# A change to a kernel

A Trainium2 kernel in Tile. Each change is traced through the code before it is run; then its result is given, and at the end why.

## The inputs

The reference program's inputs, by name, type and shape:

~~~text
x: float32 [4096, 512]
adj: int32 [4096, 4096]
L0_gnn_WQ: float32 [512, 512]
L0_gnn_WK: float32 [512, 512]
L0_gnn_WV: float32 [512, 512]
L0_gnn_we: float32 [1, 64]
L0_gnn_be: float32 [1]
L1_gnn_W_self: float32 [512, 512]
L1_gnn_b_self: float32 [512]
L1_gnn_W_nb: float32 [512, 512]
L1_gnn_b_nb: float32 [512]
L1_gnn_W_comb: float32 [1024, 512]
L1_gnn_b_comb: float32 [512]
~~~

## The kernel

This version passes the check below. Parts that the changes do not touch are left out, as marked.

~~~python
from contextlib import ExitStack
import concourse.bass as bass
import concourse.tile as tile
from concourse import mybir
from concourse.bass import ds, ts
from concourse.masks import make_identity
from concourse._compat import with_exitstack
F32 = mybir.dt.float32
BF16 = mybir.dt.bfloat16
I32 = mybir.dt.int32
AF = mybir.ActivationFunctionType
ALU = mybir.AluOpType
AX = mybir.AxisListType
PSUM = bass.MemoryType.PSUM
DRAM = bass.MemoryType.DRAM
P = 128
D = 512
NC = D // P
H = 8
HD = D // H
# ... lines 21 to 23 left out
TIE = -(2.0**-25)
def layernorm(nc, pool, x, xn, n):
    st = pool.tile([P, n, 6], F32, tag="ln_st", name="ln_st")
# ... lines 27 to 69 left out
):
    nc = tc.nc
    N = x.shape[0]
    KT = N // P
    TB = 4
# ... lines 75 to 81 left out
    QCH = 1024
    dram = ctx.enter_context(tc.tile_pool(name="dram", bufs=1, space=DRAM))
# ... lines 84 to 94 left out
    with ExitStack() as l0:
# ... lines 96 to 99 left out
        with ExitStack() as pa:
            wp = pa.enter_context(tc.tile_pool(name="w", bufs=1))
            ap = pa.enter_context(tc.tile_pool(name="a", bufs=2))
            pst = pa.enter_context(tc.tile_pool(name="pst", bufs=2, space=PSUM))
            psm = pa.enter_context(tc.tile_pool(name="psm", bufs=4, space=PSUM))
# ... lines 105 to 126 left out
            for b in range(NB):
# ... lines 128 to 140 left out
                for w_s, isq in ((wq_s, True), (wk_s, False)):
                    for e in range(NC):
                        pm = psm.tile([P, TB * P], F32, tag="pm", name="pm")
# ... lines 144 to 166 left out
                for t in range(TB):
                    pm = psm.tile([P, H, HD], F32, tag="pm", name="pv")
# ... lines 169 to 176 left out
                    for g in range(2):
                        dst = vS[:, b * TB + t] if g == 0 else vst[:, t]
# ... lines 179 to 196 left out
        with ExitStack() as pb:
            bp = pb.enter_context(tc.tile_pool(name="b", bufs=2))
            b3 = pb.enter_context(tc.tile_pool(name="b3", bufs=3))
# ... lines 200 to 202 left out
            def load_tile(g, qt):
# ... lines 204 to 208 left out
                for j in range(N // QCH):
                    at = b3.tile([P, QCH], I32, tag="adj", name="adj")
# ... lines 211 to 228 left out
            def compare(u, s, hf):
                S, m = u["S"][s], u["m"][s]
# ... lines 231 to 235 left out
            def scores(u, j):
                g, qt, pr = u["at"]
# ... lines 238 to 256 left out
            def rowmax(u, hf):
                for s in range(2):
                    S, m = u["S"][s], u["m"][s]
# ... lines 260 to 283 left out
            def values(u, k, hT):
                g, qt, pr = u["at"]
                s, gi = divmod(k, NG)
                if gi == 0:
                    u["av"] = ps_a.tile([P, 3 * HD], F32, tag="av", name="av")
                for i in range(G8):
                    kt = gi * G8 + i
                    nc.tensor.matmul(
                        u["av"],
                        hT[:, i, :],
                        vS[:, kt, 2 * pr + s].rearrange("p t d -> p (t d)"),
                        start=(kt == 0),
                        stop=(kt == KT - 1),
                    )
                if gi == NG - 1:
                    nc.vector.tensor_reduce(
                        u["o"][:, ts(2 * pr + s, HD)],
                        u["av"].rearrange("p (t d) -> p d t", t=3),
                        AX.X,
                        ALU.add,
                    )
                    if pr == 1 and s == 1:
                        xo = bp.tile([P, 2 * P], F32, tag="xo", name="xo")
                        nc.vector.scalar_tensor_tensor(
                            xo, u["o"], 1.0 / H, u["xg"], ALU.mult, ALU.add
                        )
                        nc.gpsimd.dma_start(x1_d[ts(qt, P), ts(g, 2 * P)], xo)
            tiles = [(g, qt) for g in range(2) for qt in range(KT)]
# ... lines 312 to 314 left out
            for ti in range(len(tiles) + 1):
                for pr in range(2):
                    u = None
                    if ti < len(tiles):
# ... lines 319 to 324 left out
                        u = {
                            "at": (g, qt, pr), "qT": qT, "xg": xg, "am": am, "o": o,
                            "S": [b3.tile([P, N], F32, tag="S", name="S") for _ in range(2)],
# ... lines 328 to 347 left out
                    if prev is not None:
                        values(prev, NK - 1, hT)
                        pg, pqt, ppr = prev["at"]
# ... lines 351 to 364 left out
    with ExitStack() as l1:
        rp = l1.enter_context(tc.tile_pool(name="l1res", bufs=1))
# ... lines 367 to 371 left out
        R = rp.tile([P, KT, D], F32, tag="R", name="R")
        with ExitStack() as pf:
            fp = pf.enter_context(tc.tile_pool(name="fold", bufs=1))
            pst = pf.enter_context(tc.tile_pool(name="pst1", bufs=2, space=PSUM))
            psm = pf.enter_context(tc.tile_pool(name="psm1", bufs=4, space=PSUM))
            wS = fp.tile([P, NC, D], F32, tag="wS", name="wS")
            wN = fp.tile([P, NC, D], F32, tag="wN", name="wN")
            bb = fp.tile([P, D], F32, tag="bb", name="bb")
            nc.sync.dma_start(bb, bcomb.rearrange("(o d) -> o d", o=1).to_broadcast([P, D]))
            with tc.tile_pool(name="foldtmp", bufs=1) as ft:
                for k, (wT, bias, dst) in enumerate(((wselfT, bself, wS), (wnbT, bnb, wN))):
                    wt = ft.tile([P, NC, D], F32, tag="wt", name="wt")
                    nc.sync.dma_start(wt, wT.rearrange("(c p) f -> p c f", p=P))
                    wc = ft.tile([P, NC, D], F32, tag="wc", name="wc")
# ... lines 386 to 391 left out
                    for i in range(NC):
                        pm = psm.tile([P, D], F32, tag="pm", name="pmw")
# ... lines 394 to 399 left out
                    pm = psm.tile([P, D], F32, tag="pm", name="pmb")
# ... lines 401 to 406 left out
            for qt in range(KT):
# ... lines 408 to 416 left out
                pg = psm.tile([P, D], F32, tag="pm", name="pg")
                pr_ = psm.tile([P, D], F32, tag="pm", name="pr")
# ... lines 419 to 424 left out
                nc.vector.tensor_tensor(R[:, qt, :], pr_, bb, ALU.add)
        with ExitStack() as pc:
            cp = pc.enter_context(tc.tile_pool(name="c", bufs=3))
            psc = pc.enter_context(tc.tile_pool(name="psc", bufs=2, space=PSUM))
            for qt in range(KT):
                mT = cp.tile([P, KT, P], BF16, tag="mT1", name="mT1")
                nc.sync.dma_start(mT, mT_d[qt])
                x1 = cp.tile([P, D], F32, tag="x1", name="x1")
                nc.sync.dma_start(x1, x1_d[ts(qt, P), :])
# ... lines 434 to 441 left out
                nc.vector.scalar_tensor_tensor(
                    y, pa_, rdeg[:, qt : qt + 1], R[:, qt, :], ALU.mult, ALU.add
                )
                nc.vector.scalar_tensor_tensor(y, y, 0.0, x1, ALU.max, ALU.add)
# ... lines 446 to 448 left out
LIST = 24
LEV = 4
BINS = 32
META = 64
M_PEN = LIST
M_DEG = 2 * LIST
M_LN = M_DEG + 1
M_RD = M_LN + 2
# ... lines 457 to 465 stand in the diff
def stats_of(nc, pool, x, mv):
    st = pool.tile([P, 6], F32, tag="st_s", name="st_s")
    nc.vector.bn_stats(st, x)
    nc.vector.bn_aggr(mv, st)
def newton(nc, pool, v, r, n, steps):
    c = pool.tile([P, n], F32, tag="nw_c", name="nw_c")
    for _ in range(steps):
        nc.vector.tensor_tensor(c, r, r, ALU.mult)
        nc.vector.tensor_tensor(c, c, v, ALU.mult)
        nc.vector.tensor_scalar(c, c, -0.5, 1.5, ALU.mult, ALU.add)
        nc.vector.tensor_tensor(r, r, c, ALU.mult)
@with_exitstack
def sparse_path(
    ctx, tc, x, adj, wqT, wkT, wvT, we, be, wselfT, bself, wnbT, bnb, wcomb, bcomb, out
):
    nc = tc.nc
    N = x.shape[0]
    KT = N // P
# ... lines 484 to 494 stand in the diff
    identb = cp.tile([P, P], BF16, tag="sidb", name="sidb")
    beb = cp.tile([P, 1], F32, tag="sbe", name="sbe")
    hio = cp.tile([P, H], F32, tag="hio", name="hio")
    nc.gpsimd.iota(hio, [[1, H]], base=0, channel_multiplier=0, allow_small_or_imprecise_dtypes=True)
    ones = cp.tile([P, P], F32, tag="s1", name="s1")
# ... lines 500 to 506 left out
    perm = cp.tile([P, KT], I32, tag="perm", name="perm")
    sidx = cp.tile([P, KT, LIST], I32, tag="sidx", name="sidx")
    smeta = cp.tile([P, KT, 8], F32, tag="smeta", name="smeta")
    cnts = cp.tile([P, KT], F32, tag="cnts", name="cnts")
    bb = cp.tile([P, D], F32, tag="sbb", name="sbb")
    wp = ctx.enter_context(tc.tile_pool(name="sw", bufs=1))
    EARLY_V = list(range(1, KT - 1, 2))
    late_v = [t for t in range(KT) if t not in EARLY_V]
    RING = 3
    room = wp.tile([P, KT * D], F32, tag="hT_R", name="hTall")
    def hT(t):
        k = RING + late_v0.index(t) if t in late_v0 else EARLY_V.index(t) % RING
        return room[:, ts(k, D)].rearrange("p (c q) -> p c q", q=P)
    late_v0 = list(late_v)
    spare = room[:, (RING + len(late_v)) * D :]
    ws = {}
    def load_w(name, w, tag):
# ... lines 524 to 530 stand in the diff
    with ExitStack() as pa:
        pa.enter_context(tc.manual_schedule())
        lp = pa.enter_context(tc.tile_pool(name="sl", bufs=1))
        li = pa.enter_context(ExitStack())
        ap = li.enter_context(tc.tile_pool(name="sa", bufs=2))
        l3 = pa.enter_context(ExitStack())
        a3 = l3.enter_context(tc.tile_pool(name="sa3", bufs=4))
        pst = pa.enter_context(tc.tile_pool(name="spst", bufs=2, space=PSUM))
        psm = pa.enter_context(tc.tile_pool(name="spsm", bufs=4, space=PSUM))
        psw = pa.enter_context(tc.tile_pool(name="spsw", bufs=2, space=PSUM))
        XB = 4
        st = [dict() for _ in range(KT)]
# ... lines 543 to 546 left out
        def load_adj(t):
            halves = []
            for j in range(2):
                k = (2 * t + j) % 7
                if k < 4:
                    at = a3.tile([P, N // 2], I32, tag="adjt", name="adjt")
                else:
                    at = spare[:, ts(k - 4, N // 2)].bitcast(I32)
                nc.sync.dma_start(at, adj[ts(t, P), ts(j, N // 2)])
                halves.append(at)
            st[t]["adj"] = halves
        def no_self(t):
            j, c = divmod(t * P, N // 2)
            blk = st[t]["adj"][j][:, c : c + P]
            st[t]["own"] = ap.tile([P, P], I32, tag="own", name="own", bufs=3)
# ... lines 562 to 573 left out
        nc.scalar.dma_start(web, we.to_broadcast([P, HD]))
# ... lines 575 to 582 left out
        for s in range(NPL):
            nc.vector.tensor_scalar(planes[:, s, :], ident, float(2 ** (s + 8)), None, ALU.mult)
# ... lines 585 to 593 left out
        zero = lp.tile([P, D], F32, tag="s0", name="s0")
        nc.gpsimd.memset(zero, 0.0)
        top = lp.tile([P, KT, LIST], F32, tag="top", name="top")
        degs = lp.tile([P, KT, 2], F32, tag="degs", name="degs")
        selfs = lp.tile([P, KT], F32, tag="selfs", name="selfs")
        slot0 = lp.tile([P, KT], F32, tag="slot0", name="slot0")
        tri = lp.tile([P, P], BF16, tag="tri", name="tri")
        onesb = lp.tile([P, P], BF16, tag="onesb", name="onesb")
        binv = lp.tile([P, BINS, KT], F32, tag="binv", name="binv")
# ... lines 603 to 610 stand in the diff
            nc.gpsimd.iota(
                slot0, [[P, KT]], base=-N, channel_multiplier=1,
                allow_small_or_imprecise_dtypes=True,
            )
            nc.gpsimd.memset(tri, 1.0)
# ... lines 616 to 630 left out
        def masks(t, j):
            mk = ap.tile([P, N // 2], BF16, tag="mkt", name="mkt", bufs=4)
# ... lines 633 to 636 left out
            st[t].setdefault("mk", []).append(mk)
        def of_self(t):
            junk = ap.tile([P, P], BF16, tag="junk", name="junk", bufs=1)
            nc.scalar.activation(
                junk, st[t]["own"], AF.Sigmoid, bias=sgb, scale=400.0,
# ... lines 642 to 653 left out
        def stats(t):
# ... lines 655 to 659 left out
        def deviations(t):
# ... lines 661 to 663 left out
            g = ap.tile([P, XB], I32, tag="rs_h", name="rs_h")
            nc.vector.tensor_scalar(g, v.bitcast(I32), 1, None, ALU.logical_shift_right)
            rs = meta[:, t : t + XB, M_LN]
            nc.vector.tensor_scalar(rs.bitcast(I32), g, -1.0, float(MAGIC), ALU.mult, ALU.add)
            newton(nc, ap, v, rs, XB, 3)
            nc.vector.scalar_tensor_tensor(
                meta[:, t : t + XB, M_LN + 1], mv[:, :, 0], -1.0, rs, ALU.mult, ALU.mult
            )
        def norm(t):
            hn = ap.tile([P, D], F32, tag="hn", name="hn")
            nc.scalar.activation(
                hn, st[t]["x"], AF.Relu, bias=meta[:, t, M_LN + 1 : M_LN + 2],
                scale=meta[:, t, M_LN : M_LN + 1],
            )
            st[t]["hn"] = hn
        def turned(t):
            pt = pst.tile([P, NC, P], F32, tag="pt", name="pt")
            for c in range(NC):
                nc.tensor.transpose(pt[:, c, :], st[t]["hn"][:, ts(c, P)], ident)
            st[t]["pt"] = pt
        def turned_copy(t):
            nc.scalar.copy(hT(t), st[t]["pt"])
        def keys(t):
            st[t]["pk"] = psm.tile([P, D], F32, tag="pm", name="pk")
            project(st[t]["pk"], hT(t), ws["wk"])
        def keys_out(t):
            ks = ap.tile([P, D], F32, tag="ks", name="ks")
            nc.vector.scalar_tensor_tensor(
                ks.rearrange("p (h d) -> p h d", h=H),
# ... lines 693 to 699 stand in the diff
            return pv
# ... lines 701 to 707 stand in the diff
            nc.gpsimd.dma_start(W_d[ts(t, P), :], ww)
        def top24(dst, src, w1, w2):
            nc.vector.max(dst[:, 0:8], src)
            nc.vector.match_replace(w1, dst[:, 0:8], src, 0.0)
            nc.vector.max(dst[:, 8:16], w1)
            nc.vector.match_replace(w2, dst[:, 8:16], w1, 0.0)
            nc.vector.max(dst[:, 16:24], w2)
# ... lines 715 to 719 left out
        NBM = 8
        def decode(t0, n):
            W = n * LIST
            src = top[:, t0 : t0 + n, :].rearrange("p t l -> p (t l)")
            nc.vector.tensor_reduce(flag_col(), top[:, t0 : t0 + n, LIST - 1], AX.X, ALU.max)
            wi = lp.tile([P, NBM * LIST], I32, tag="d_wi", name="d_wi")[:, :W]
            nc.vector.tensor_copy(wi, src)
            ji = lp.tile([P, NBM * LIST], I32, tag="d_ji", name="d_ji")[:, :W]
            nc.vector.tensor_scalar(ji, wi, SEG - 1, None, ALU.bitwise_and)
            jf = lp.tile([P, NBM * LIST], F32, tag="d_jf", name="d_jf")[:, :W]
            nc.vector.tensor_scalar(jf, ji, float(1 - 127 * SEG), None, ALU.add)
            nc.vector.tensor_scalar(wi, wi, 8, None, ALU.logical_shift_right)
            wf = lp.tile([P, NBM * LIST], F32, tag="d_wf", name="d_wf")[:, :W]
            nc.vector.tensor_copy(wf, wi)
            cand = lp.tile([P, NBM, LEV, LIST], F32, tag="d_cand", name="d_cand")[:, :n]
            pb = lp.tile([P, NBM * LIST], I32, tag="d_pb", name="d_pb")[:, :W]
            yield
            for l in range(LEV):
                nc.vector.tensor_scalar(pb, wf.bitcast(I32), 0x7F800000, None, ALU.bitwise_and)
# ... lines 739 to 750 left out
            lf = lp.tile([P, NBM, LIST], F32, tag="d_lf", name="d_lf")[:, :n]
            w1 = lp.tile([P, LEV * LIST], F32, tag="d_w1", name="d_w1")
            w2 = lp.tile([P, LEV * LIST], F32, tag="d_w2", name="d_w2")
# ... lines 754 to 759 left out
            mt = meta[:, t0 : t0 + n, :]
            nc.vector.tensor_reduce(
                mt[:, :, M_DEG], cand.rearrange("p t l k -> p t (l k)"), AX.X, ALU.add
            )
            yield
            z = lp.tile([P, NBM, LIST], F32, tag="d_z", name="d_z")[:, :n]
            nc.vector.tensor_scalar(z, lf, 0.0, float(N + 1), ALU.is_le, ALU.mult)
            nc.vector.scalar_tensor_tensor(
                mt[:, :, 1:LIST], lf[:, :, 0 : LIST - 1], -1.0, z[:, :, 0 : LIST - 1],
                ALU.add, ALU.add,
            )
            rd = mt[:, :, M_RD]
            sf = selfs[:, t0 : t0 + n]
            nc.vector.tensor_tensor(rd, mt[:, :, M_DEG], sf, ALU.add)
            nc.vector.tensor_scalar(rd, rd, 1.0, None, ALU.max)
            nc.vector.reciprocal(rd, rd)
            nc.vector.tensor_tensor(mt[:, :, M_RD + 1], rd, sf, ALU.mult)
            yield
            yield
            nc.gpsimd.tensor_tensor(mt[:, :, 0], slot0[:, t0 : t0 + n], sf, ALU.mult)
            nc.gpsimd.tensor_scalar(mt[:, :, 0], mt[:, :, 0], float(N), None, ALU.add)
            pen = mt[:, :, M_PEN : M_PEN + LIST]
# ... lines 782 to 788 stand in the diff
                step(t, *args)
        for t in range(XB):
            stats(t)
        deviations(0)
        norm(0)
        turned(0)
        for t in range(XB, 2 * XB - 1):
            stats(t)
        decoding = None
        def decode_some(n):
            for _ in range(n):
                next(decoding, None)
        FROM_X = KT // 2
        for t in range(KT):
# ... lines 803 to 809 stand in the diff
            on(masks, t, 0)
            on(turned_copy, t)
            on(masks, t, 1)
            on(of_self, t)
            on(norm, t + 1)
            on(keys_out, t - 1)
            if t - 1 in EARLY_V:
                values_out(t - 1, st[t - 1]["pv"], ap, nc.gpsimd)
            on(words_out, t - 2)
            on(pack, t - 1)
            on(keys, t)
            if t in EARLY_V:
                st[t]["pv"] = values(t, psm)
            on(turned, t + 1)
# ... lines 824 to 827 left out
            on(words_top, t - 2)
            on(stats, t + 2 * XB - 1)
            if t % XB == 0 and t + XB < KT:
                deviations(t + XB)
            if t - 1 in BATCHES[1:]:
                if decoding:
                    decode_some(99)
                k = BATCHES.index(t - 1)
                decoding = decode(BATCHES[k - 1], BATCHES[k] - BATCHES[k - 1])
            if decoding:
                decode_some(2 if t < 28 else 4)
        load_w("wq", wqT, "w_a")
# ... lines 840 to 846 stand in the diff
            nc.sync.dma_start(b, bias.rearrange("(c p) -> p c", p=P))
        l3.close()
        fo = pa.enter_context(tc.tile_pool(name="sfo", bufs=3))
        def more_values(n):
            for t in late_v[:n]:
                values_out(t, values(t, psm), fo, nc.scalar)
            del late_v[:n]
# ... lines 854 to 858 left out
        rank = rk.tile([P, KT], I32, tag="rank", name="rank")
        nc.vector.tensor_scalar(rank, degc, float(BINS - 1), None, ALU.min)
        nc.vector.tensor_copy(degc, rank)
        oh = rk.tile([P, BINS, KT], BF16, tag="r_oh", name="r_oh")
        nc.vector.tensor_tensor(
            oh, degc.unsqueeze(1).to_broadcast([P, BINS, KT]), binv, ALU.is_equal
# ... lines 865 to 869 left out
        pts = [psm.tile([P, HF], F32, tag="pm", name="r_pt") for k in range(2)]
        for k in range(2):
            nc.tensor.matmul(pts[k], onesb, ohf[:, ts(k, HF)], start=True, stop=True)
            nc.scalar.copy(tot[:, ts(k, HF)], pts[k])
        pps = [psm.tile([P, HF], F32, tag="pm", name="r_pp") for k in range(2)]
# ... lines 875 to 903 left out
        nc.vector.tensor_tensor(
            ohr, rf[:, 1, :].unsqueeze(2).to_broadcast([P, KT, KT]),
            pio[:, 0:KT].unsqueeze(1).to_broadcast([P, KT, KT]), ALU.is_equal,
        )
        nc.vector.tensor_tensor(
            ohp[:, 0:HK, :], rf[:, 0, 0:HK].unsqueeze(2).to_broadcast([P, HK, P]),
            pio.unsqueeze(1).to_broadcast([P, HK, P]), ALU.is_equal,
# ... lines 911 to 913 left out
        nc.vector.tensor_tensor(
            tk[:, :, 1, :], ohr, pio[:, 0:KT].unsqueeze(2).to_broadcast([P, KT, KT]), ALU.mult
        )
        pp = psm.tile([P, 2, KT], F32, tag="pm", name="r_pm")
# ... lines 918 to 927 left out
        nc.vector.tensor_copy(p0, pp[:, 0, :])
        nc.vector.scalar_tensor_tensor(perm, pp[:, 1, :], float(P), p0, ALU.mult, ALU.add)
    with ExitStack() as pb:
        gp = pb.enter_context(tc.tile_pool(name="sg", bufs=4))
        bp = pb.enter_context(tc.tile_pool(name="sb", bufs=2))
# ... lines 933 to 944 stand in the diff
                nc.gpsimd.memset(gap, 0.0)
            new = nc.gpsimd.indirect_dma_start(
                out=dst, out_offset=bass.IndirectOffsetOnAxis(ap=perm[:, r : r + 1], axis=0),
                in_=src, in_offset=None,
            )
            for old in puts:
                tc.declare_no_dep(new.ins, old.ins, reason="disjoint rows")
            puts.append(new)
            last[0] = new
        puts, last = [], [None]
        gap = cp.tile([P, 1], F32, tag="gap", name="gap")
        def transposed(src):
            pt = pst.tile([P, NC, P], F32, tag="tr", name="tr")
            for c in range(NC):
                nc.tensor.transpose(pt[:, c, :], src[:, ts(c, P)], ident)
# ... lines 960 to 967 stand in the diff
        def query_norm(r):
            s = st[r]
            nc.scalar.copy(smeta[:, r, :], s["km"][:, D + M_DEG : D + M_DEG + 8])
            s["hq"] = bp.tile([P, D], F32, tag="hn", name="hq")
            nc.scalar.activation(
# ... lines 973 to 975 left out
        def query_turn(r):
            st[r]["hqp"] = transposed(st[r]["hq"])
        def query_copy(r):
            s = st[r]
            s["hqT"] = bp.tile([P, NC, P], F32, tag="hqT", name="hqT")
            nc.scalar.copy(s["hqT"], s["hqp"])
        def query(r):
            s = st[r]
            s["q"] = psq.tile([P, D], F32, tag="q", name="q")
            project(s["q"], s["hqT"], ws["wq"])
        def key_gathers(r):
            S = CAPS[r]
            tiles = [(st[r]["km"][:, 0:D].unsqueeze(1), 0, 1)]
# ... lines 989 to 1004 stand in the diff
            for kk, g0, g in s["kg"]:
                pr = bp.tile([P, GRP, D], F32, tag="pr", name="pr", bufs=1)
                nc.vector.tensor_tensor(
                    pr[:, :g, :], s["q"].unsqueeze(1).to_broadcast([P, g, D]), kk, ALU.mult
                )
                nc.vector.tensor_reduce(
                    sc[:, g0 : g0 + g, :],
                    pr[:, :g, :].rearrange("p g (h d) -> p g h d", h=H), AX.X, ALU.add,
                )
            s["sc"] = sc
        def winners(r):
            s = st[r]
            S = CAPS[r]
            sc = s["sc"]
            idf = s["km"][:, D : D + LIST]
            pen = s["km"][:, D + M_PEN : D + M_PEN + LIST]
            nc.vector.tensor_tensor(
                sc[:, :S, :], sc[:, :S, :], pen[:, :S].unsqueeze(2).to_broadcast([P, S, H]),
                ALU.add,
            )
            m = bp.tile([P, H], F32, tag="m", name="m")
            nc.vector.tensor_reduce(
                m, sc[:, :S, :].rearrange("p s h -> p h s"), AX.X, ALU.max
            )
            nc.vector.tensor_tensor(
# ... lines 1030 to 1035 stand in the diff
                sc[:, :S, :], sc[:, :S, :], idf[:, :S].unsqueeze(2).to_broadcast([P, S, H]),
                ALU.mult,
            )
            win = bp.tile([P, H], F32, tag="win", name="win")
# ... lines 1040 to 1046 stand in the diff
        def layer1_stats(r):
# ... lines 1048 to 1054 stand in the diff
            nc.vector.tensor_scalar(v, mv[:, 1:2], EPS, None, ALU.add)
            rs = bp.tile([P, 1], F32, tag="rs1", name="rs1")
            nc.scalar.activation(rs, v, AF.Sqrt)
            s.update(xo=xo, mv=mv, v=v, rs=rs)
        def layer1_norm(r):
            s = st[r]
            xo, mv, v, rs = (s[k] for k in ("xo", "mv", "v", "rs"))
            nc.vector.reciprocal(rs, rs)
            newton(nc, bp, v, rs, 1, 1)
            nb = bp.tile([P, 1], F32, tag="nb1", name="nb1")
            nc.vector.scalar_tensor_tensor(nb, mv[:, 0:1], -1.0, rs, ALU.mult, ALU.mult)
            hn = bp.tile([P, D], F32, tag="hn1", name="hn1")
            nc.scalar.activation(hn, xo, AF.Relu, bias=nb, scale=rs)
            s["hn"] = hn
        def layer1_turn(r):
            st[r]["hnp"] = transposed(st[r]["hn"])
        def layer1_copy(r):
            s = st[r]
            s["hT1"] = bp.tile([P, NC, P], F32, tag="hT1", name="hT1")
            nc.scalar.copy(s["hT1"], s["hnp"])
        def layer1(r):
            s = st[r]
            for k, w in (("pg", wN), ("pr", wS)):
                s[k] = psm.tile([P, D], F32, tag="pm", name=k)
                project(s[k], s["hT1"], w)
        def layer1_move(r):
            s = st[r]
            s["gs"] = bp.tile([P, D], F32, tag="gs", name="gs")
# ... lines 1083 to 1100 stand in the diff
                )
                nc.sync.dma_start(
                    F[:, ds((2 * k + 1) * NC, NC), :],
                    wcomb[ts(k, D), :].rearrange("(c p) f -> p c f", p=P),
                )
                for c in range(NC):
# ... lines 1107 to 1134 stand in the diff
            for r in range(DENSE):
                gather(wg[:, r, :], W_d[:, :], perm[:, r : r + 1])
            return wg
        def dense_turn(wg):
            wT = wp.tile([P, 2, DENSE, P], I32, tag="w_a", name="wT")
            for a in range(0, DENSE, 2):
                pt = pst.tile([P, NC, P], F32, tag="tr", name="tr")
                for h in range(2):
                    for b in range(2):
                        nc.tensor.transpose(pt[:, 2 * h + b, :], wg[:, a + b, ts(h, P)], ident)
                nc.vector.tensor_copy(
# ... lines 1146 to 1220 stand in the diff
    r = 0
    while r < KT:
        e = r
        while e < KT and CAPS[e] == CAPS[r]:
            e += 1
        nc.vector.tensor_scalar(
            over[:, r:e], smeta[:, r:e, 0], float(CAPS[r] - 1), 256.0, ALU.is_gt, ALU.mult
        )
        r = e
    nc.vector.tensor_scalar(cnts, cnts, float(H), 256.0, ALU.not_equal, ALU.mult)
    nc.vector.tensor_tensor(over, over, cnts, ALU.max)
    nc.vector.tensor_tensor(over, over, flags, ALU.max)
    with tc.tile_pool(name="spsf", bufs=1, space=PSUM) as psf:
        fm = fp.tile([P, 1], F32, tag="fm", name="fm")
        nc.vector.tensor_reduce(fm, over, AX.X, ALU.max)
        nc.vector.tensor_scalar(fm, fm, 256.0, None, ALU.is_ge)
        fps = psf.tile([1, 1], F32, tag="fp", name="fp")
        nc.tensor.matmul(fps, fm, ones[:, 0:1], start=True, stop=True)
        fi = cp.tile([1, 1], I32, tag="fi", name="fi")
        nc.vector.tensor_copy(fi, fps)
    fl.close()
    with ExitStack() as pd:
        dp = pd.enter_context(tc.tile_pool(name="sd", bufs=4))
        gp = pd.enter_context(tc.tile_pool(name="sdg", bufs=3))
        psd = pd.enter_context(tc.tile_pool(name="spsd", bufs=1, space=PSUM))
# ... lines 1246 to 1249 left out
        def dense_mask(s):
            mk = gp.tile([P, 2, DENSE, P], F32, tag="mk", name="mk")
            nc.vector.tensor_scalar(
                mk.rearrange("p h b q -> p (h b q)").bitcast(I32),
                wT.rearrange("p h b q -> p (h b q)"), 22 - s, 0x40000000,
# ... lines 1255 to 1257 left out
        def dense_keys(s):
            gk = gp.tile([P, 2, D], F32, tag="gk", name="gk")
            nc.scalar.dma_start(
                gk, G_d[ds(s * SEG, SEG), :].rearrange("(h p) f -> p h f", p=P)
            )
            keys[s] = gk
        def dense_sum(s):
            todo = [(h, r) for h in range(2) for r in range(DENSE)]
            if s == NPL - 1:
                todo.sort(key=lambda hr: hr[1])
            for h, r in todo:
                nc.tensor.matmul(
# ... lines 1270 to 1281 stand in the diff
        def put():
            put_rows(out[:, :], *done.pop(0))
        def total(g, n):
            acc = dp.tile([P, D], F32, tag="acc", name="acc", bufs=2)
            nc.vector.tensor_reduce(
                acc, g[:, 0:n, :].rearrange("p n f -> p f n"), AX.X, ALU.add
            )
            return acc
        def halved(g, n):
            while n > 1:
# ... lines 1292 to 1298 left out
        nc.vector.tensor_scalar(half, smeta[:, 0:DENSE, M_RD - M_DEG], 0.5, None, ALU.mult)
        done = []
        puts.clear()
# ... lines 1302 to 1311 left out
        for r in range(DENSE, KT):
            n = CAPS[r] - 1
# ... lines 1314 to 1335 left out
def kernel_body(tc, *args):
    left = sparse_path(tc, *args)
# ... lines 1338 to 1343 left out
        nc.dram_tensor(n, a.shape, mybir.dt.from_np(a.dtype), kind="ExternalInput").ap()
# ... lines 1345 to 1369 left out
~~~

## The check

Each version is built for the chip and then run in the instruction-level simulator with its race detector on. The run must end, and the outputs must be finite and agree with the reference within bounds. A version can fail by a data race, a semaphore race, a deadlock, NaN or inf, wrong values, a read of memory that it has not written, or a refusal by the build. The simulator fills memory that was never written with NaN and refuses most reads of bytes that still belong to an earlier tile. Tile gives a tile its slot at its first write; tiles of one tag take their slots in the order in which the code first writes them, while other ready work may be reordered; a deadlock over slots is found when the kernel is built.

## Change 1, to the kernel above

~~~diff
--- before.py
+++ after.py
@@ -457,9 +457,13 @@
 ROW = D + META
 M_X = ROW
 ROWX = ROW + D
+VKX = D + ROWX
 CAPS = (24, 15, 14, 13, 12, 12, 12, 11, 11, 11, 10, 10, 10, 10, 9, 9,
         9, 9, 9, 8, 8, 8, 8, 8, 7, 7, 7, 7, 6, 6, 6, 5)
 GRP = 4
+VTILE = 16
+LISTV = CAPS[VTILE]
+FIRST = 7
 GMAX = 10
 DENSE = 8
 MAGIC = 0x5F3759DF
@@ -484,11 +488,10 @@
     TB = 2
     NB = KT // TB
     dram = ctx.enter_context(tc.tile_pool(name="sdram", bufs=1, space=DRAM))
-    K_d = dram.tile([N + P, ROWX], F32, tag="K_d", name="K_d")
-    V_d = dram.tile([N * H, HD], F32, tag="V_d", name="V_d")
+    K_d = dram.tile([N + P, VKX], F32, tag="K_d", name="K_d")
     G_d = dram.tile([N + P, D], F32, tag="G_d", name="G_d")
     W_d = dram.tile([N, SEG], F32, tag="W_d", name="W_d")
-    X1_d = dram.tile([N, D], F32, tag="X1_d", name="X1_d")
+    X1_d = dram.tile([N, 2, D], F32, tag="X1_d", name="X1_d")
     cp = ctx.enter_context(tc.tile_pool(name="sconst", bufs=1))
     ident = cp.tile([P, P], F32, tag="sid", name="sid")
     make_identity(nc, ident)
@@ -524,7 +527,6 @@
         t = wp.tile([P, NC, D], F32, tag=tag, name=name)
         nc.sync.dma_start(t, w.rearrange("(c p) f -> p c f", p=P))
         ws[name] = t
-    V_w = V_d.rearrange("(n h) d -> n (h d)", h=H)
     def project(dst, h, w):
         for c in range(NC):
             nc.tensor.matmul(dst, h[:, c, :], w[:, c, :], start=(c == 0), stop=(c == NC - 1))
@@ -603,8 +605,8 @@
         pio = lp.tile([P, P], F32, tag="pio", name="pio")
         pcol = lp.tile([P, 1], F32, tag="pcol", name="pcol")
         def pads():
-            for c in range(0, ROWX, D):
-                w = min(D, ROWX - c)
+            for c in range(0, VKX, D):
+                w = min(D, VKX - c)
                 nc.gpsimd.dma_start(K_d[N : N + P, c : c + w], zero[:, 0:w])
             nc.gpsimd.dma_start(G_d[N : N + P, :], zero)
         def tables():
@@ -693,7 +695,7 @@
                 st[t]["pk"].rearrange("p (h d) -> p h d", h=H), HD**-0.5,
                 web.unsqueeze(1).to_broadcast([P, H, HD]), ALU.mult, ALU.add,
             )
-            nc.gpsimd.dma_start(K_d[ts(t, P), 0:D], ks)
+            nc.gpsimd.dma_start(K_d[ts(t, P), D : 2 * D], ks)
         def values(t, ps):
             pv = ps.tile([P, D], F32, tag="pm", name="pv")
             project(pv, hT(t), ws["wv"])
@@ -701,7 +703,7 @@
         def values_out(t, pv, pool, eng):
             vs = pool.tile([P, D], F32, tag="gs", name="vs")
             nc.scalar.activation(vs, pv, AF.Copy, scale=1.0 / H)
-            eng.dma_start(V_w[ts(t, P), :], vs)
+            eng.dma_start(K_d[ts(t, P), 0:D], vs)
         def words_out(t):
             ww = ap.tile([P, SEG], F32, tag="ww", name="ww")
             nc.scalar.copy(ww, st[t]["pw"])
@@ -782,7 +784,7 @@
             nc.gpsimd.tensor_scalar(pen, mt[:, :, 0:LIST], float(N), NEG, ALU.is_ge, ALU.mult)
             nc.gpsimd.tensor_scalar(pen, pen, beb, None, ALU.add)
             nc.gpsimd.dma_start(
-                K_d[ds(t0 * P, n * P), D:ROW].rearrange("(t p) f -> p t f", p=P), mt
+                K_d[ds(t0 * P, n * P), 2 * D : D + ROW].rearrange("(t p) f -> p t f", p=P), mt
             )
         def on(step, t, *args):
             if 0 <= t < KT:
@@ -803,7 +805,7 @@
             on(load_x, t + 2 * XB)
             on(load_adj, t + 2)
             if t < FROM_X:
-                nc.sync.dma_start(K_d[ts(t, P), M_X:ROWX], st[t]["x"])
+                nc.sync.dma_start(K_d[ts(t, P), D + M_X : VKX], st[t]["x"])
             if t == 3:
                 nc.scalar.dma_start(beb, be.rearrange("(o d) -> o d", o=1).to_broadcast([P, 1]))
             on(no_self, t + 1)
@@ -840,7 +842,7 @@
         for b in range(4):
             n = (KT - FROM_X) * P // 4
             nc.sync.dma_start(
-                K_d[ds(FROM_X * P + b * n, n), M_X:ROWX], x[ds(FROM_X * P + b * n, n), :]
+                K_d[ds(FROM_X * P + b * n, n), D + M_X : VKX], x[ds(FROM_X * P + b * n, n), :]
             )
         nc.sync.dma_start(bb, bcomb.rearrange("(o d) -> o d", o=1).to_broadcast([P, D]))
         for b, bias in zip(bcs, (bself, bnb)):
@@ -933,12 +935,13 @@
         xp = pb.enter_context(tc.tile_pool(name="sbx", bufs=8))
         psq = pb.enter_context(tc.tile_pool(name="spsq", bufs=2, space=PSUM))
         pst = pb.enter_context(tc.tile_pool(name="spst2", bufs=2, space=PSUM))
-        psm = pb.enter_context(tc.tile_pool(name="spsm2", bufs=4, space=PSUM))
+        psm = pb.enter_context(tc.tile_pool(name="spsm2", bufs=3, space=PSUM))
+        psk = pb.enter_context(tc.tile_pool(name="spsk", bufs=1, space=PSUM))
         pb.enter_context(tc.manual_schedule())
-        def gather(dst, src, idx):
+        def gather(dst, src, idx, at=0):
             last[0] = nc.gpsimd.indirect_dma_start(
                 out=dst, out_offset=None, in_=src,
-                in_offset=bass.IndirectOffsetOnAxis(ap=idx, axis=0),
+                in_offset=bass.IndirectOffsetOnAxis(ap=idx, axis=0), element_offset=at,
             )
         def put_rows(dst, r, src):
             if puts and puts[-1] is last[0]:
@@ -960,8 +963,15 @@
             return pt
         st = [dict() for _ in range(KT)]
         def rows(r):
-            km = xp.tile([P, ROWX], F32, tag="km", name="km", bufs=8)
-            gather(km, K_d[:, :], perm[:, r : r + 1])
+            if r in fused:
+                k = fused.index(r) % OWNS
+                own = big[:, OWN0 + k * VKX : OWN0 + (k + 1) * VKX]
+                gather(own, K_d[:, :], perm[:, r : r + 1])
+                km = own[:, D:VKX]
+                st[r]["own"] = own
+            else:
+                km = xp.tile([P, ROWX], F32, tag="km", name="km", bufs=8)
+                gather(km, K_d[:, :], perm[:, r : r + 1], D)
             st[r].update(km=km, xg=km[:, M_X:ROWX])
         def lists(r):
             nc.vector.tensor_copy(sidx[:, r, :], st[r]["km"][:, D : D + LIST])
@@ -989,16 +999,29 @@
             todo = []
             for g0 in range(1, S, GRP):
                 g = min(GRP, S - g0)
+                if r in fused:
+                    kv = big[:, ds((g0 - 1) * 2 * D, g * 2 * D)].rearrange(
+                        "p (g d) -> p g d", d=2 * D
+                    )
+                    for i in range(g):
+                        todo.append((kv[:, i, :], K_d[:, :], sidx[:, r, g0 + i : g0 + i + 1]))
+                    tiles.append((kv[:, :, D:], g0, g))
+                    continue
                 kg = gp.tile([P, GRP, D], F32, tag="kg", name="kg")
                 for i in range(g):
-                    todo.append((kg[:, i, :], K_d[:, :], sidx[:, r, g0 + i : g0 + i + 1]))
+                    todo.append((kg[:, i, :], K_d[:, :], sidx[:, r, g0 + i : g0 + i + 1], D))
                 tiles.append((kg[:, :g, :], g0, g))
             st[r]["kg"] = tiles
             return todo
         def value_gathers(r):
             s = st[r]
-            s["o"] = xp.tile([P, D], F32, tag="o", name="o", bufs=2)
-            return [(s["o"][:, ts(h, HD)], V_d[:, :], s["vi"][:, h : h + 1]) for h in range(H)]
+            s["o"] = xp.tile([P, D], F32, tag="o", name="o", bufs=3)
+            return [(s["o"][:, ts(h, HD)], V_h, s["vi"][:, h : h + 1]) for h in range(H)]
+        V_h = K_d.rearrange("n (a d) -> (n a) d", d=HD)
+        def own_values(r):
+            s = st[r]
+            s["o"] = xp.tile([P, D], F32, tag="o", name="o", bufs=3)
+            nc.scalar.copy(s["o"], s["own"][:, 0:D])
         def scores(r):
             s = st[r]
             sc = bp.tile([P, LIST, H], F32, tag="sc", name="sc")
@@ -1030,6 +1053,18 @@
                 sc[:, :S, :], sc[:, :S, :], m.unsqueeze(1).to_broadcast([P, S, H]), ALU.subtract
             )
             scf = sc[:, :S, :].rearrange("p s h -> p (s h)")
+            if r in fused:
+                best = psk.tile([P, LISTV, H], F32, tag="best", name="best")[:, :S, :]
+                bf = best.rearrange("p s h -> p (s h)")
+                nc.vector.tensor_scalar(bf, scf, TIE, None, ALU.is_ge)
+                for k in range(1, S):
+                    nc.vector.copy_predicated(
+                        s["o"].rearrange("p (h d) -> p h d", h=H),
+                        best[:, k, :].bitcast(I32).unsqueeze(2).to_broadcast([P, H, HD]),
+                        big[:, ds((k - 1) * 2 * D, D)].rearrange("p (h d) -> p h d", h=H),
+                    )
+                nc.vector.tensor_reduce(cnts[:, r : r + 1], bf, AX.X, ALU.add)
+                return
             nc.vector.tensor_scalar(scf, scf, TIE, None, ALU.is_ge)
             nc.vector.tensor_reduce(cnts[:, r : r + 1], scf, AX.X, ALU.add)
             nc.vector.tensor_tensor(
@@ -1040,7 +1075,7 @@
             nc.vector.tensor_reduce(
                 win, sc[:, :S, :].rearrange("p s h -> p h s"), AX.X, ALU.add
             )
-            nc.vector.tensor_scalar(win, win, float(N - 1), float(H), ALU.min, ALU.mult)
+            nc.vector.tensor_scalar(win, win, float(N - 1), float(VKX // HD), ALU.min, ALU.mult)
             vi = xp.tile([P, H], I32, tag="vi", name="vi")
             nc.vector.tensor_tensor(vi, win, hio, ALU.add)
             s["vi"] = vi
@@ -1048,7 +1083,7 @@
             s = st[r]
             xo = xp.tile([P, D], F32, tag="xo", name="xo", bufs=2)
             nc.vector.tensor_tensor(xo, s["xg"], s["o"], ALU.add)
-            nc.sync.dma_start(X1_d[ts(r, P), :], xo)
+            nc.sync.dma_start(X1_d[ts(r, P), 0, :], xo)
             mv = bp.tile([P, 2], F32, tag="mv1", name="mv1")
             stats_of(nc, bp, xo, mv)
             v = bp.tile([P, 1], F32, tag="v1", name="v1")
@@ -1083,18 +1118,17 @@
             nc.scalar.copy(s["gs"], s["pg"])
         def layer1_out(r):
             s = st[r]
-            own = bp.tile([P, D], F32, tag="own", name="own", bufs=1)
+            own = bp.tile([P, D], F32, tag="own", name="own")
             nc.vector.scalar_tensor_tensor(
                 own, s["pg"], smeta[:, r, M_RD + 1 - M_DEG : M_RD + 2 - M_DEG], bb,
                 ALU.mult, ALU.add,
             )
-            nc.vector.tensor_tensor(R[:, r, :], s["pr"], own, ALU.add)
+            nc.vector.tensor_tensor(own, s["pr"], own, ALU.add)
+            nc.sync.dma_start(X1_d[ts(r, P), 1, :], own)
         def scatter(r):
             put_rows(G_d[:, :], r, st[r]["gs"])
             st[r] = None
-        F = None
         def load_fold():
-            F = wp.tile([P, 4 * NC + 2, D], F32, tag="hT_R", name="sF")
             for k, wT in enumerate((wselfT, wnbT)):
                 nc.sync.dma_start(
                     F[:, ds(2 * k * NC, NC), :], wT.rearrange("(c p) f -> p c f", p=P)
@@ -1107,28 +1141,25 @@
                     nc.vector.tensor_copy(
                         F[:, 4 * NC + k, ts(c, P)], bcs[k][:, c : c + 1].to_broadcast([P, P])
                     )
-            return F
-        folded = [None, None]
-        def fold(k):
-            folded[k] = []
-            wc = F[:, ds((2 * k + 1) * NC, NC), :]
-            for i in range(NC):
+        folded = []
+        def fold(*parts):
+            for k, i, pm in folded:
+                if i < NC:
+                    nc.scalar.copy((wS, wN)[k][:, i, :], pm)
+                else:
+                    nc.vector.tensor_tensor(bb, pm, bb, ALU.add)
+            folded.clear()
+            for k, i in parts:
                 pm = psm.tile([P, D], F32, tag="pm", name="pmw")
-                project(pm, F[:, ds(2 * k * NC, NC), ts(i, P)], wc)
-                folded[k].append(pm)
-        def fold_copy(k):
-            for i, pm in enumerate(folded[k]):
-                nc.scalar.copy((wS, wN)[k][:, i, :], pm)
-            folded[k] = psm.tile([P, D], F32, tag="pm", name="pmb")
-            project(
-                folded[k], F[:, 4 * NC + k, :].rearrange("p (c q) -> p c q", q=P),
-                F[:, ds((2 * k + 1) * NC, NC), :],
-            )
-        def fold_bias(k):
-            nc.vector.tensor_tensor(bb, folded[k], bb, ALU.add)
+                if i < NC:
+                    left = F[:, ds(2 * k * NC, NC), ts(i, P)]
+                else:
+                    left = F[:, 4 * NC + k, :].rearrange("p (c q) -> p c q", q=P)
+                project(pm, left, F[:, ds((2 * k + 1) * NC, NC), :])
+                folded.append((k, i, pm))
         between = {
-            2: [(fold, 0)], 3: [(fold_copy, 0)], 4: [(fold_bias, 0), (fold, 1)],
-            5: [(fold_copy, 1)], 6: [(fold_bias, 1)],
+            2: [(0, 0), (0, 1), (0, 2)], 3: [(0, 3), (1, 0), (1, 1)],
+            4: [(1, 2), (1, 3), (0, NC)], 5: [(1, NC)], 6: [],
         }
         def dense_words():
             wg = bp.tile([P, DENSE, SEG], F32, tag="pr", name="wg", bufs=1)
@@ -1146,75 +1177,123 @@
                     wT[:, :, a : a + 2, :], pt.rearrange("p (h b) q -> p h b q", h=2)
                 )
             return wT
-        def on(step, r):
-            if 0 <= r < KT:
-                return step(r)
+        fused, apart = list(range(VTILE, KT)), list(range(VTILE))
+        turns = apart[:FIRST]
+        left, last, m = apart[FIRST:], fused[-3:], KT - FIRST - 3
+        n = m - len(left)
+        for k in range(m):
+            f = (k + 1) * n // m
+            turns.append(fused[f - 1] if f > k * n // m else left.pop(0))
+        turns += last
+        pos = {r: p for p, r in enumerate(turns)}
+        OWN0 = (LISTV - 1) * 2 * D
+        OWNS = (KT * D - OWN0) // VKX
+        plan = {k: {} for k in ("value", "stats", "turn", "layer1", "move")}
+        ready, tail = [], []
+        for r in turns:
+            p = pos[r]
+            if r in fused:
+                ready.append((p + 1, p, r))
+            else:
+                v = p + 3 if p + 2 > FIRST and turns[p + 2] in apart else p + 2
+                plan["value"][r] = v
+                ready.append((v + 1, p, r))
+        i = 0
+        while ready:
+            ripe = sorted(e for e in ready if e[0] <= i)
+            for e in ripe[: 2 if i >= KT - 4 else 1]:
+                ready.remove(e)
+                r = e[2]
+                plan["stats"][r] = i
+                plan["turn"][r] = t = i if i >= KT - 1 else i + 1
+                if t + 1 < KT:
+                    plan["layer1"][r] = t + 1
+                    plan["move"][r] = t + 2
+                else:
+                    tail.append(r)
+            i += 1
+        def on(step, i):
+            if 0 <= i < KT:
+                return step(turns[i])
             return []
-        LAST = {
-            "value": {KT - 1: KT},
-            "stats": {KT - 1: KT + 1},
-            "turn": {KT - 3: KT, KT - 2: KT + 1, KT - 1: KT + 1},
-            "copy": {KT - 3: KT + 1, KT - 2: KT + 2, KT - 1: KT + 3},
-            "layer1": {
-                KT - 5: KT, KT - 4: KT + 1, KT - 3: KT + 2, KT - 2: KT + 2, KT - 1: KT + 3
-            },
-            "move": {
-                KT - 5: KT + 1, KT - 4: KT + 2, KT - 3: KT + 3, KT - 2: KT + 3, KT - 1: KT + 4
-            },
-        }
-        def late(step, kind, i, lag):
+        def late(step, kind, i):
             out_ = []
-            for r in range(KT):
-                if LAST[kind].get(r, r + lag) == i:
+            for r in turns:
+                if plan[kind].get(r) == i:
                     out_ += step(r) or []
             return out_
-        for i in range(-5, KT + 5):
+        big = None
+        for i in range(-5, KT + 1):
             if i == 1:
-                F = load_fold()
+                big = wp.tile([P, KT * D], F32, tag="hT_R", name="big")
+                F = big[:, 0 : (4 * NC + 2) * D].rearrange("p (c f) -> p c f", f=D)
+                load_fold()
             if i == 3:
                 wS = wp.tile([P, NC, D], F32, tag="w_b", name="swS")
                 wN = bp.tile([P, NC, D], F32, tag="swN", name="swN", bufs=1)
-            if i == 7:
-                R = wp.tile([P, KT, D], F32, tag="hT_R", name="sR")
             if i == KT:
-                late(layer1_stats, "stats", i, 3)
-            a, b = on(key_gathers, i), late(value_gathers, "value", i, 2)
+                late(layer1_stats, "stats", i)
+                late(layer1_norm, "stats", i)
+            a, b = on(key_gathers, i), late(value_gathers, "value", i)
             while a or b:
                 for q, n in ((a, max(1, round(len(a) / max(1, len(b))))), (b, 1)):
                     for g in q[:n]:
                         gather(*g)
                     del q[:n]
             on(rows, i + 5)
+            late(layer1_move, "move", i)
             on(query_copy, i + 2)
-            late(layer1_copy, "copy", i, 5)
-            late(layer1_move, "move", i, 7)
-            if i >= KT:
-                late(layer1_out, "move", i, 7)
-            if i != KT:
-                late(layer1_stats, "stats", i, 3)
+            late(layer1_copy, "layer1", i)
+            if 0 <= i < KT and turns[i] in fused:
+                own_values(turns[i])
+            if i == KT:
+                late(layer1_out, "move", i)
+            else:
+                late(layer1_stats, "stats", i)
             on(query_norm, i + 4)
             on(query, i + 1)
-            late(layer1, "layer1", i, 6)
-            if i == KT + 3:
-                wT = dense_turn(wg)
+            if i in between:
+                fold(*between[i])
+            late(layer1, "layer1", i)
             if i in (-1, 0):
                 n = 5 if i < 0 else KT
                 for t in late_v[:n]:
                     values_out(t, values(t, psm), bp, nc.sync)
                 del late_v[:n]
-            for step, k in between.get(i, ()):
-                step(k)
             on(scores, i)
             if i < KT:
-                late(layer1_out, "move", i, 7)
-            late(scatter, "move", i, 7)
-            if i == KT + 1:
+                late(layer1_out, "move", i)
+            late(scatter, "move", i)
+            if i < KT:
+                on(winners, i)
+                late(layer1_norm, "stats", i)
+            on(query_turn, i + 3)
+            if i < KT:
+                late(layer1_turn, "turn", i)
+            on(lists, i + 4)
+        hTs = gp.tile([P, GRP, NC, P], F32, tag="kg", name="hTs")
+        gss = gp.tile([P, GRP, D], F32, tag="kg", name="gss")
+        for k, r in enumerate(tail):
+            s = st[r]
+            if plan["turn"][r] == KT:
+                layer1_turn(r)
+            s["hT1"] = hTs[:, k]
+            nc.scalar.copy(s["hT1"], s["hnp"])
+            s["pg"] = psm.tile([P, D], F32, tag="pm", name="pg")
+            project(s["pg"], s["hT1"], wN)
+            if k == 1:
                 wg = dense_words()
-            on(winners, i)
-            late(layer1_norm, "stats", i, 3)
-            on(query_turn, i + 3)
-            late(layer1_turn, "turn", i, 4)
-            on(lists, i + 4)
+            s["gs"] = gss[:, k]
+            nc.scalar.copy(s["gs"], s["pg"])
+            put_rows(G_d[:, :], r, s["gs"])
+        for k, r in enumerate(tail):
+            s = st[r]
+            s["pr"] = psm.tile([P, D], F32, tag="pm", name="pr")
+            project(s["pr"], s["hT1"], wS)
+            if k == 0:
+                wT = dense_turn(wg)
+            s["pg"] = s["gs"]
+            layer1_out(r)
     fl = ExitStack()
     fp = fl.enter_context(tc.tile_pool(name="sfl", bufs=1))
     over = fp.tile([P, KT], F32, tag="over", name="over")
@@ -1270,12 +1349,17 @@
                     dacc[r], masks[s][:, h, r, :], keys[s][:, h, :],
                     start=(s == 0 and h == 0), stop=(s == NPL - 1 and h == 1),
                 )
+        x1r = wp.tile([P, KT * D], F32, tag="hT_R", name="x1r")
+        XS = KT // 2
         def load_x1(r):
-            x1 = dp.tile([P, D], F32, tag="x1", name="x1", bufs=9)
-            nc.sync.dma_start(x1, X1_d[ts(r, P), :])
+            k = x1n[0] % XS
+            x1n[0] += 1
+            x1 = x1r[:, ts(k, 2 * D)].rearrange("p (a f) -> p a f", a=2)
+            nc.sync.dma_start(x1, X1_d[ts(r, P), :, :])
             return x1
+        x1n = [0]
         def finish(r, acc, by, x1):
-            y = R[:, r, :]
+            x1, y = x1[:, 0, :], x1[:, 1, :]
             nc.vector.scalar_tensor_tensor(y, acc, by, y, ALU.mult, ALU.add)
             nc.vector.scalar_tensor_tensor(y, y, 0.0, x1, ALU.max, ALU.add)
             done.append((r, y))
~~~

### Trace

1. Hunks in order.
- Constants: VKX = 512 + 1088 = 1600, VTILE = 16, LISTV = CAPS[16], FIRST = 7.
- DRAM: V_d goes, and V is stored in K_d columns 0:512, K in 512:1024, meta from 1024, x to 1600; X1_d gains a second half per row.
- pads and the K, V, meta and x writes move to the new columns.
- Pools: psm 4 to 3 banks, new psk of 1; gather takes an element offset.
- rows, key_gathers, own_values: fused rows use views of `big` (tag hT_R).
- winners: fused rows choose V by `copy_predicated` from PSUM `best`; the index scale becomes 25.
- layer1_out sends its sum to X1_d; `R` goes.
- fold becomes (k, i) parts over psm; F becomes a view of `big`.
- The turn order and `plan` replace LAST; a tail follows the loop.
- The end loads x1 and the layer-1 rest into `x1r` (hT_R).

2. K_d layout. The writes cover 0:512 (V), 512:1024 (K), `2 * D : D + ROW` = 1024:1088 (meta) and `D + M_X : VKX` = 1088:1600 (x). That is all 1600 columns, and pads cover c = 0, 512, 1024, 1536 with w = 512, 512, 512, 64. An apart row reads 1088 elements from offset 512 and ends at 1600. V_h has 1600/64 = 25 rows per node, and the scale is `VKX // HD` = 25; the largest index, 4095*25+7 = 102382, is exact in fp32. The layout agrees.

3. PSUM. 2 + 2 + 3 + 1 = 8 banks. `best` is 9*8*4 = 288 bytes, fp32, written by VectorE. In `copy_predicated` only the mask comes from PSUM, while data and destination are SBUF; the Trainium skill's PSUM page allows VectorE one PSUM tensor input. The mask word for 1.0 is nonzero. No fault here.

4. Does psm with three slots block? At i = 6 `layer1` for turn 1 writes pg and pr while turn 0's pg and pr last until `layer1_out`, which the code emits later in that pass. The TensorE write waits for a VectorE read. That read follows scores(6), whose q was projected at i = 5, ahead on TensorE. Nothing VectorE needs before it stands behind the blocked matmul, so the printed lines show no cycle.

5. Turn order. CAPS has 16 entries on its first line, so CAPS[16] = 9 and LISTV = 9. left = 9 tiles, m = 32 - 7 - 3 = 22, n = 13. Positions 0 to 6 are tiles 0 to 6. At k = 0, f = 13//22 = 0, so position 7 is apart. At k = 1, f = 26//22 = 1 > 0, so position 8 is fused[0], tile 16. At k = 18, f = 247//22 = 11 > 234//22 = 10, so position 25 is fused[10]. Positions 29, 30, 31 are fused[13..15].
The name `last` is rebound to a three-element list, but gather only sets `last[0]`, and `turns += last` has already copied it. That closes.

6. Regions of `big`. OWN0 = 8*1024 = 8192 floats; OWNS = (16384 - 8192)//1600 = 5; the slots end at 8192 + 8000 = 16192, in bounds. kv views fill 0 to at most 8192. F covers `0 : (4 * NC + 2) * D` = 0:9216. Its two bias rows, `F[:, 4 * NC + k, :]`, lie at 8192:8704 and 8704:9216. Own slot 0 is 8192:9792. Does a fused row land in slot 0 while the biases are still wanted?

7. `on(rows, i + 5)` handles position 8 at i = 3. Tile 16 has fused index 0, so `gather(own, K_d[:, :], ...)` writes 8192:9792 then. The fold plan reads bias row 0 at `4: [..., (0, NC)]` and bias row 1 at `5: [(1, NC)]`. Both reads come after the gather in code order. They are accesses to one tile, so Tile orders the matmuls behind the gather, and they read tile 16's V row (columns 0:512) and K row (columns 512:1024) in place of the broadcast biases. Nothing reloads them: load_fold runs once, at i = 1. `bb` then takes a product of V or K with wcomb, and `layer1_out` adds bb to every row. The data are finite and initialised, so this gives no NaN and no refused read.

8. Do own slots otherwise live long enough? fused[10] (position 25) and fused[15] (position 31) both have index % 5 = 0. rows for position 31 runs at i = 26. fused[10] becomes ready at p + 1 = 26, so its `layer1_stats`, which reads `s["xg"]` inside that slot, is at i = 26 at the earliest. In the pass for 26, `on(rows, i + 5)` stands before `late(layer1_stats, "stats", i)`. The x of fused[10] is therefore replaced by the x of tile 31 before `xo` is formed. x1 for that whole tile is wrong, again finite and in Tile's order.

9. Is V safe between fused turns? key_gathers for the next fused turn writes kv at the next i, after winners of this i in code; Tile's write-after-read holds them apart. The kv of position 8 is written at i = 8, after the folds end. `own_values` runs at i = p, before the slot of step 8 is reused. These close.

10. Start of `big`: late_v values read room at i = -1 and 0, and big is first written at i = 1. Order holds by tag.

11. Plan and tail. One stats per pass runs from i = 3: positions 0 to 5 ripen at 3 to 8, position 6 at 9, position 8 at 9 and position 7 at 11, with passes 9 to 13 all filled. With two from i = 28, 25 + 4 = 29 are done by i = 29 if no pass is idle, leaving 3 for the tail against GRP = 4 in `hTs`. The hand run stopped at 13, so this is likely rather than complete.

12. Space. R's 64 KiB slot is reused by big and x1r under the same tag; `o` and `own` each grow by one 2 KiB buffer, psm shrinks in PSUM, and the dp x1 buffers go. The total cannot be formed from the printed lines.

13. Weighing. Steps 7 and 8 hold on every schedule, because Tile preserves the program order of the overlapping accesses: no race arises, and the wrong bytes are read in good order. The bias clash shifts all layer-1 sums, and the slot clash gives a whole tile another tile's x, far beyond a rounding bound. The slot pressure of step 4 is the only rival seen, and it shows no cycle. The forecast is a run that ends with finite, wrong outputs.

Verdict before the run: it gives wrong values (chance of passing: 4 in 100).

### Result

The version deadlocked.

~~~text
DeadlockException: Deadlock detected!
Tile x1r_7518 (needed by I-7607, InstDMACopy from kernel.py::1358) is waiting for a slot of tag 'hT_R' of pool 'sw' (bufs=1); all of that tag's slots are held by big_3295.
Tile hn1_7185 (needed by I-7186, InstActivation from kernel.py::1102) is waiting for a slot of tag 'hn1' (without tag= or offset=, a tile's tag is its name) of pool 'sb' (bufs=2); all of that tag's slots are held by hn1_7067, hn1_7077.
Tile pr_7143 (needed by I-7144, InstMatmult from kernel.py::532) is waiting for a slot of tag 'pm' of pool 'spsm2' (bufs=3); all of that tag's slots are held by pg_7128, pg_7138, pr_7133.
If the tiles on a line above must be live at the same time, raise bufs= for their tag or give some of them another tag.
  line 1452, in kernel: r = _run(program(arrays), [arrays], core_ids=[0])
  line 1434, in program: with tile.TileContext(nc) as tc:
~~~

## Trying a fix

The plan admits two stats in passes 28 and 29, so `layer1` in pass 30 asks for four `pm` banks: `pg_7128`, `pr_7133`, `pg_7138`, `pr_7143`. The change set `spsm2` to 3. The first pair's `layer1_move` and `layer1_out` stand in pass 31. TensorE blocks on `pr_7143` before turning `hn1_7067` and `hn1_7077`; ScalarE blocks on `hn1_7185` before pass 31's moves. `big_3295` stays held, so `x1r_7518` waits too. The first tile of a pair must be moved and finished within its own pass; no ninth bank exists. The overwrites of steps 7 and 8 also need mending: biases go to chunks 30 and 31, free until pass 10, and positions 29 to 31 gather rows after stats, in passes 25 to 27.

~~~diff
--- before.py
+++ after.py
@@ -1113,4 +1113,6 @@
                 s[k] = psm.tile([P, D], F32, tag="pm", name=k)
                 project(s[k], s["hT1"], w)
+            if r not in plan["move"]:
+                layer1_move(r)
         def layer1_move(r):
             s = st[r]
@@ -1140,5 +1142,5 @@
                 for c in range(NC):
                     nc.vector.tensor_copy(
-                        F[:, 4 * NC + k, ts(c, P)], bcs[k][:, c : c + 1].to_broadcast([P, P])
+                        F[:, KT - 2 + k, ts(c, P)], bcs[k][:, c : c + 1].to_broadcast([P, P])
                     )
         folded = []
@@ -1155,5 +1157,5 @@
                     left = F[:, ds(2 * k * NC, NC), ts(i, P)]
                 else:
-                    left = F[:, 4 * NC + k, :].rearrange("p (c q) -> p c q", q=P)
+                    left = F[:, KT - 2 + k, :].rearrange("p (c q) -> p c q", q=P)
                 project(pm, left, F[:, ds((2 * k + 1) * NC, NC), :])
                 folded.append((k, i, pm))
@@ -1189,5 +1191,5 @@
         OWN0 = (LISTV - 1) * 2 * D
         OWNS = (KT * D - OWN0) // VKX
-        plan = {k: {} for k in ("value", "stats", "turn", "layer1", "move")}
+        plan = {k: {} for k in ("value", "stats", "turn", "layer1", "move", "out")}
         ready, tail = [], []
         for r in turns:
@@ -1202,5 +1204,6 @@
         while ready:
             ripe = sorted(e for e in ready if e[0] <= i)
-            for e in ripe[: 2 if i >= KT - 4 else 1]:
+            ripe = ripe[: 2 if i >= KT - 4 else 1]
+            for e in ripe:
                 ready.remove(e)
                 r = e[2]
@@ -1209,5 +1212,7 @@
                 if t + 1 < KT:
                     plan["layer1"][r] = t + 1
-                    plan["move"][r] = t + 2
+                    plan["out"][r] = t + 2 if e is ripe[-1] else t + 1
+                    if e is ripe[-1]:
+                        plan["move"][r] = t + 2
                 else:
                     tail.append(r)
@@ -1227,5 +1232,5 @@
             if i == 1:
                 big = wp.tile([P, KT * D], F32, tag="hT_R", name="big")
-                F = big[:, 0 : (4 * NC + 2) * D].rearrange("p (c f) -> p c f", f=D)
+                F = big.rearrange("p (c f) -> p c f", f=D)
                 load_fold()
             if i == 3:
@@ -1241,5 +1246,6 @@
                         gather(*g)
                     del q[:n]
-            on(rows, i + 5)
+            if i < KT - 8:
+                on(rows, i + 5)
             late(layer1_move, "move", i)
             on(query_copy, i + 2)
@@ -1248,7 +1254,9 @@
                 own_values(turns[i])
             if i == KT:
-                late(layer1_out, "move", i)
+                late(layer1_out, "out", i)
             else:
                 late(layer1_stats, "stats", i)
+            if i >= KT - 7:
+                on(rows, i + 4)
             on(query_norm, i + 4)
             on(query, i + 1)
@@ -1263,6 +1271,6 @@
             on(scores, i)
             if i < KT:
-                late(layer1_out, "move", i)
-            late(scatter, "move", i)
+                late(layer1_out, "out", i)
+            late(scatter, "out", i)
             if i < KT:
                 on(winners, i)
~~~

The second `pr` of a pair now waits for the first tile's copy and `layer1_out` in the same pass. Those follow `scores`, whose query product is already ahead on TensorE, so no cycle remains. The two `gs` buffers suffice, since a scatter precedes each reuse, and the tail keeps three tiles. The bias rows and the three late slots no longer clash. The risk lies in left-out lines after the loop, where `x1r` reuses 16 places, and in faults that the deadlock hid. Chance of passing: 66 in 100.

The patched version passed the check.

The run confirms that the build finds an order and that outputs agree; the patched version was not run on a chip. The patch cures the fault for the check. "must be moved and finished within its own pass" is false: by the code, `bufs=3` on `hn1` would also break the reported cycle, though the printed lines do not show that SBUF has room for it. The argument that "no cycle remains" is incomplete. In pass 30 the tile at position 25 still holds two `pm` slots, so the first `pr` of the pair (position 24) has to wait for a slot. `late` walks `turns`, so the `layer1_out` of position 24, which reads that `pr`, is written before the one of position 25. If that `pr` had to wait for position 25's `layer1_out`, the written order on VectorE would close a cycle there. The passing build shows that the written order can run. The bias and row hunks follow from the code but were not tested alone. Given up are one pass of lead for three row gathers and the later move of a pair's first tile.

## Why change 1 failed

The rule comes from the message and the code: a slot is reused only after its readers, and here those stand, directly or through another engine, behind the waiters. The kernel before the change had four `pm` slots, enough for the four tiles of the two rows that its `LAST` put in `layer1` at `KT` and again at `KT + 2`.

On a chip. The build stops while the instructions are being ordered, so no program exists and nothing reaches a chip.

The trace in hindsight. Step 4 went wrong. It tested `psm` only at i = 6, one row per pass, and closed with "the printed lines show no cycle". It never tried `2 if i >= KT - 4 else 1` against three slots, nor the ScalarE copy in `layer1_move`. Step 11 used that rule but "stopped at 13". Running `ready` to 30 would have shown two rows in `layer1` at 30 and a third live `hn1`. No step counted `hn1`. Step 13 then dismissed the rival and forecast a run that ends, which was false.

Steps 7 and 8 named faults that are sound by the code, but the version that holds them never got as far as running. Step 8 understates: `fused[10]` takes stats at 27, and `fused[8]` and `fused[9]` (stats 24 and 26) are also overwritten, by rows at 24 and 25. The patched version has neither fault: its bias rows lie in chunks `KT - 2` and `KT - 1`, which no row gather reaches before i = 10, after the folds, and the last three rows are gathered behind the stats of the tiles they replace.

To carry over. When a change cuts a pool's slots or alters which passes use them, run the schedule through every pass, the last ones included. Count each tag's live tiles in each pass, and follow every freeing read along its engine's written order to see what it waits behind.
